# A change to a kernel

A Trainium2 kernel in raw Bass. Each change is traced through the code before it is run; then its result is given, and at the end why.

## The inputs

From the reference program:

~~~python
kernel_name = 'mk_conv_preact_d1_conv_nchw384_946706'
_drawn_inputs = setup_inputs
def setup_inputs(seed: int = 0):
    np.random.seed(seed)
    _w = jnp.asarray
    def _rec_inputs():
        import jax
        import jax.numpy as jnp
        _gk = jax.random.key(seed)
        x = -4.65e-05 + 0.9999 * jax.random.normal(jax.random.fold_in(_gk, 1), (32, 384, 64, 64), jnp.float32)
        return x
    x = _rec_inputs()
    def _L0_conv_setup():
        import jax, jax.numpy as jnp
        from jax import lax
        import numpy as np
        H, W = (64, 64)
        K = 5
        SIGMA = 0.5
        CHAN_PER_POS = 8
        INIT_STRIDE = 16
        BATCH = 32
        def _num_offsets(h, w, s):
            ny = (h - s) // s * 2 + 1
            nx = (w - s) // s * 2 + 1
            return (ny, nx, ny * nx - 1)
        def _displace(x, off_int):
            _, _, _, h, w = x.shape
            def shift_one(xp, dxy):
                dx, dy = (dxy[0], dxy[1])
                ys = jnp.arange(h) - dy
                xs = jnp.arange(w) - dx
                ym = (ys >= 0) & (ys < h)
                xm = (xs >= 0) & (xs < w)
                ysc = jnp.clip(ys, 0, h - 1)
                xsc = jnp.clip(xs, 0, w - 1)
                out = xp[:, :, ysc][:, :, :, xsc]
                return out * (ym[:, None] & xm[None, :]).astype(xp.dtype)
            return jax.vmap(shift_one, in_axes=(1, 0), out_axes=1)(x, off_int)
        key = jax.random.key(seed)
        k1, k2 = jax.random.split(key)
        ny, nx, npos = _num_offsets(H, W, INIT_STRIDE)
        C = npos * CHAN_PER_POS
        x = jax.random.normal(k1, (BATCH, C, H, W), dtype=jnp.float32)
        offs = []
        for ih in range(-(ny // 2), ny // 2 + 1):
            for iw in range(-(nx // 2), nx // 2 + 1):
                if ih == 0 and iw == 0:
                    continue
                offs.append([iw * INIT_STRIDE, ih * INIT_STRIDE])
        offset = jnp.asarray(np.array(offs, dtype=np.float32))
        offset = offset + jax.random.uniform(k2, offset.shape, dtype=jnp.float32, minval=-0.4, maxval=0.4)
        return {'x': x, 'offset': offset}
    _L0_conv_all = _L0_conv_setup()
    _L0_conv_in = {k: v for k, v in _L0_conv_all.items() if k in ('offset', )}
    del _L0_conv_all
    return {
        "x": x,
        "L0_conv_offset": _L0_conv_in["offset"],
    }
def setup_inputs(seed=0):
    import zlib
    import numpy as np
    out = dict(_drawn_inputs(seed))
    spreads = {}
    factors = {}
    for name, (base, spread) in spreads.items():
        noise = np.random.default_rng([zlib.crc32(name.encode()), seed]).standard_normal(out[name].shape)
        drawn = base * np.exp(spread * noise) if base else spread * noise
        out[name] = jnp.asarray(drawn.astype(out[name].dtype))
    for name, factor in factors.items():
        out[name] = (out[name] * factor).astype(out[name].dtype)
    return out
~~~

## The kernel

This version passes the check below.

~~~python
import concourse.bass as bass
from concourse import mybir
from contextlib import ExitStack
F32 = mybir.dt.float32
I32 = mybir.dt.int32
ALU = mybir.AluOpType
ACT = mybir.ActivationFunctionType
AX = mybir.AxisListType
BATCH, CH, HW = 32, 384, 64
P = 128
POSITIONS = 48
B = 2
LANES = 4
R = 4
BLOCKS = HW // R
SUPER = 24
NSUPER = CH // SUPER
Q = SUPER // LANES
POS = 3
QP = Q // POS
GROUPS = 2
QG = Q // GROUPS
ROW = R * HW
STEP = Q * ROW
HALF = QG * ROW
CHUNK = 2 * ROW
CHUNKS = QG
STEPS = BATCH // B
TOTAL = NSUPER * STEPS
SLOTS = 16
PAIR = 2
LEAD = 2
AHEAD = PAIR * (LEAD + 2)
RING = 4
BEHIND = 2
KINDS = R + 1
TAPS = 5
EPS = 1e-5
ROUND = 12582912.0
FAR = 200.0
OUT = 1024.0
def displaced_conv(nc: bass.Bass, x: bass.AP, offset: bass.AP, out: bass.AP):
    def tiled(a):
        return a.rearrange("(m b) (s q a) (h r) w -> m b s (a h) q (r w)", b=B, s=NSUPER, q=Q, a=LANES, r=R)
    x_t, out_t = tiled(x), tiled(out)
    off_row = offset.rearrange("(o p) k -> o (p k)", o=1)
    with ExitStack() as ctx:
        def sb(name, shape, dt=F32):
            return ctx.enter_context(nc.sbuf_tensor(name, shape, dt))
        def sem(name):
            return ctx.enter_context(nc.semaphore(name))
        xin = sb("xin", [P, SLOTS, Q, ROW])
        norm = sb("norm", [P, 2, R, Q * HW])
        y = sb("y", [P, 2, POS, R, LANES, 32])
        stats = sb("stats", [P, RING, PAIR, CHUNKS, 3 * GROUPS])
        summands = sb("summands", [P, PAIR, CHUNKS, 3 * GROUPS])
        both = sb("both", [P, 2, PAIR * GROUPS, 3])
        mean_sq = sb("mean_sq", [P, 2, PAIR * GROUPS])
        minus_mean = sb("minus_mean", [P, 2, PAIR * GROUPS])
        inner = sb("inner", [P, 2, PAIR * GROUPS])
        spread = sb("spread", [P, 2, PAIR * GROUPS])
        var = sb("var", [P, 2, PAIR * GROUPS])
        rstd = sb("rstd", [P, 2, PAIR * GROUPS])
        bias = sb("bias", [P, 2, PAIR * GROUPS])
        mhalf = sb("mhalf", [P, PAIR * GROUPS])
        ones = sb("ones", [P, P])
        next_ay = sb("next_ay", [P, POS, R, P])
        ay = sb("ay", [P, POS, R, P])
        ax = sb("ax", [P, POS, HW])
        lane_i = sb("lane_i", [P, 1], I32)
        lane = sb("lane", [P, 1])
        half_lane = sb("half_lane", [P, 1])
        low_a = sb("low_a", [P, 1])
        low = sb("low", [P, 1])
        image = sb("image", [P, 1])
        same = sb("same", [P, B])
        back = sb("back", [P, 1])
        column_i = sb("column_i", [P, P // B, B], I32)
        column = sb("column", [P, P // B, B])
        grid_i = sb("grid_i", [P, KINDS, HW], I32)
        grid = sb("grid", [P, KINDS, HW])
        src_i = sb("src_i", [P, KINDS], I32)
        src = sb("src", [P, KINDS])
        off = sb("off", [P, POSITIONS, 2])
        offc = sb("offc", [P, POSITIONS, 2])
        rnd_a = sb("rnd_a", [P, POSITIONS, 2])
        rnd = sb("rnd", [P, POSITIONS, 2])
        sub = sb("sub", [P, POSITIONS, 2])
        tap = sb("tap", [P, TAPS, POSITIONS * 2])
        tap_sq = sb("tap_sq", [P, TAPS, POSITIONS * 2])
        tap_e = sb("tap_e", [P, TAPS, POSITIONS * 2])
        tap_sum = sb("tap_sum", [P, POSITIONS, 2])
        tap_inv = sb("tap_inv", [P, POSITIONS, 2])
        shift5 = sb("shift5", [P, POSITIONS, KINDS])
        sub5 = sb("sub5", [P, POSITIONS, KINDS])
        gain = sb("gain", [P, POSITIONS])
        place5 = sb("place5", [P, POSITIONS, KINDS])
        ok_lo = sb("ok_lo", [P, POSITIONS, KINDS])
        ok_hi = sb("ok_hi", [P, POSITIONS, KINDS])
        valid5 = sb("valid5", [P, POSITIONS, KINDS])
        far5 = sb("far5", [P, POSITIONS, KINDS])
        place = sb("place", [P, POSITIONS, KINDS])
        t_int = sb("t_int", [P, POS, KINDS, HW])
        t_full = sb("t_full", [P, POS, KINDS, HW])
        t_isq = sb("t_isq", [P, POS, KINDS, HW])
        t_fsq = sb("t_fsq", [P, POS, KINDS, HW])
        t_exp = sb("t_exp", [P, POS, KINDS, HW])
        t_msk = sb("t_msk", [P, POS, KINDS, HW])
        next_ax = sb("next_ax", [P, POS, HW])
        ps = ctx.enter_context(nc.psum_tensor("ps", [P, 2, LANES, 512], F32))
        SUMS = slice(POS * P, POS * P + PAIR * GROUPS * 9)
        loaded = [sem(f"loaded{i}") for i in range(SLOTS)]
        stored = [sem(f"stored{i}") for i in range(SLOTS)]
        off_loaded = sem("off_loaded")
        bn_done = sem("bn_done")
        summands_free = sem("summands_free")
        copied = sem("copied")
        first_summands = sem("first_summands")
        summands_ready = sem("summands_ready")
        stat_summed = sem("stat_summed")
        first_sums = sem("first_sums")
        sums_ready = sem("sums_ready")
        small = sem("small")
        coef_ready = sem("coef_ready")
        norm0_ready = sem("norm0_ready")
        norm1_ready = sem("norm1_ready")
        norm1_free = sem("norm1_free")
        y_done = sem("y_done")
        y_ready = sem("y_ready")
        x_started = sem("x_started")
        x_done = sem("x_done")
        result0_ready = sem("result0_ready")
        result1_ready = sem("result1_ready")
        consts = sem("consts")
        filled = sem("filled")
        shifts = sem("shifts")
        prep = sem("prep")
        taps_sq = sem("taps_sq")
        taps_exp = sem("taps_exp")
        dist_ready = sem("dist_ready")
        sq_ready = sem("sq_ready")
        exp_ready = sem("exp_ready")
        made = sem("made")
        next_ax_ready = sem("next_ax_ready")
        next_ay_ready = sem("next_ay_ready")
        mats_ready = [sem(f"mats{k}_ready") for k in range(POS)]
        ax_ready = sem("ax_ready")
        block = ctx.enter_context(nc.Block())
        SMALLS = 6
        ADDS = 2
        PAIRS = TOTAL // PAIR
        SPARE = 1
        IOTAS = 2 * LANES + 1 + LANES + 2 * 2
        FILLS = 2
        def run(step):
            def superblock(c, head=False, tail=False):
                for s in range(STEPS):
                    step(c, s, head, tail)
            superblock(0, head=True)
            with nc_engine[0].Fori(1, NSUPER - 1) as c:
                superblock(c)
            superblock(NSUPER - 1, tail=True)
        nc_engine = [None]
        @block.sync
        def _(sync):
            sync.dma_start(off[:, :, :], off_row.to_broadcast([P, 2 * POSITIONS])).then_inc(off_loaded, 16)
            def load(c, s):
                for b in range(B):
                    sync.dma_start(xin[b:P:B, s], x_t[s, b, c]).then_inc(loaded[s], 16)
            for s in range(SLOTS):
                load(0, s)
            with sync.Fori(1, NSUPER) as c:
                for s in range(SLOTS):
                    sync.wait_ge(stored[s], 16 * B * c)
                    load(c, s)
            for s in range(SLOTS):
                sync.wait_ge(stored[s], 16 * B * NSUPER)
        @block.gpsimd
        def _(pool):
            nc_engine[0] = pool
            for a in range(LANES):
                rows = slice(32 * a, 32 * a + 32)
                pool.iota(grid_i[rows, 0:R, :], pattern=[[1, R], [-1, R], [-R, BLOCKS]], base=0,
                          channel_multiplier=R // B).then_inc(consts, 1)
                pool.iota(src_i[rows, 0:R], pattern=[[1, R]], base=0, channel_multiplier=R // B).then_inc(consts, 1)
                pool.iota(lane_i[rows], pattern=[[0, 1]], base=0, channel_multiplier=1).then_inc(consts, 1)
            pool.wait_ge(consts, 3 * LANES)
            pool.iota(column_i[:], pattern=[[0, P // B], [1, B]], base=0, channel_multiplier=0).then_inc(consts, 1)
            pool.wait_ge(consts, 3 * LANES + 1)
            for q in range(QP):
                rows = slice(64 * q, 64 * q + 64)
                pool.iota(grid_i[rows, R:KINDS, :], pattern=[[0, 1], [-1, HW]], base=0,
                          channel_multiplier=1).then_inc(consts, 1)
                pool.iota(src_i[rows, R:KINDS], pattern=[[0, 1]], base=0, channel_multiplier=1).then_inc(consts, 1)
            pool.wait_ge(consts, IOTAS)
            pool.memset(mhalf[:, :], -0.5).then_inc(filled, 1)
            def whole_distances(c):
                if c is 0:
                    pool.wait_ge(shifts, 1)
                else:
                    pool.wait_ge(made, c)
                pool.tensor_tensor(t_int[:], grid[:, None, :, :].to_broadcast([P, POS, KINDS, HW]),
                                   place[:, bass.ds(POS * c, POS), :].unsqueeze(3).to_broadcast([P, POS, KINDS, HW]),
                                   ALU.add).then_inc(dist_ready, 1)
            def full_distances(c):
                pool.wait_ge(dist_ready, 2 * c + 1)
                pool.tensor_tensor(t_full[:], t_int[:],
                                   sub5[:, bass.ds(POS * c, POS), :].unsqueeze(3).to_broadcast([P, POS, KINDS, HW]),
                                   ALU.add).then_inc(dist_ready, 1)
            def column_matrices(c):
                pool.wait_ge(made, c + 1)
                if c is not 0:
                    pool.wait_ge(ax_ready, STEPS * c)
                pool.tensor_tensor(next_ax[:], t_msk[:, :, R, :],
                                   gain[:, bass.ds(POS * c, POS)].unsqueeze(2).to_broadcast([P, POS, HW]),
                                   ALU.mult).then_inc(next_ax_ready, 1)
            def make_summands(pair, j, early=False):
                pool.wait_ge(bn_done, PAIR * CHUNKS * (pair + 1))
                if pair is not 0:
                    pool.wait_ge(stat_summed, pair)
                pool.sem_inc(summands_free, 1)
                source = stats[:, j].rearrange("p t n (g f) -> p (t n g) f", f=3)
                target = summands[:].rearrange("p t n (g f) -> p (t n g) f", f=3)
                pool.tensor_scalar(target[:, :, 1:3], source[:, :, 1:3], 1.0, 0.0, ALU.mult, ALU.add).then_inc(copied, 1)
                pool.wait_ge(copied, pair + 1)
                ready = pool.tensor_tensor(target[:, :, 0:1], source[:, :, 1:2], source[:, :, 1:2], ALU.mult)
                if early:
                    ready.then_inc(first_summands, 1)
                else:
                    ready.then_inc(summands_ready, PAIR)
            def coefficients(pair, v, early=False, used=True):
                mean = both[:, v, :, 1]
                if early:
                    pool.wait_ge(first_sums, pair + 1)
                else:
                    pool.wait_ge(sums_ready, PAIR * (pair - 1))
                if used:
                    pool.wait_ge(norm0_ready, PAIR * (pair - 1))
                    pool.wait_ge(norm1_ready, PAIR * (pair - 1))
                pool.tensor_tensor(mean_sq[:, v], mean, mean, ALU.mult).then_inc(small, 1)
                pool.tensor_scalar(minus_mean[:, v], mean, -1.0, 0.0, ALU.mult, ALU.add).then_inc(small, 1)
                pool.tensor_scalar(inner[:, v], both[:, v, :, 2], 2.0 / CHUNK, EPS, ALU.mult,
                                   ALU.add).then_inc(small, 1)
                pool.wait_ge(small, SMALLS * pair + 3)
                pool.tensor_tensor(spread[:, v], inner[:, v], both[:, v, :, 0], ALU.add).then_inc(small, 1)
                pool.wait_ge(small, SMALLS * pair + 4)
                pool.tensor_tensor(var[:, v], spread[:, v], mean_sq[:, v], ALU.subtract).then_inc(small, 1)
                pool.wait_ge(small, SMALLS * pair + 5)
                pool.tensor_tensor(rstd[:, v], var[:, v], mhalf[:, :], ALU.pow).then_inc(small, 1)
                pool.wait_ge(small, SMALLS * pair + 6)
                pool.tensor_tensor(bias[:, v], minus_mean[:, v], rstd[:, v], ALU.mult).then_inc(coef_ready, 1)
            def normalise(t, s, pair, first=False):
                pool.wait_ge(coef_ready, pair + 1)
                if not first:
                    pool.wait_ge(y_done, t - 1)
                pool.sem_inc(norm1_free, 1)
                cv, col = s // PAIR % 2, GROUPS * (s % PAIR) + 1
                cols = slice(QG * HW, 2 * QG * HW)
                pool.tensor_scalar(norm[:, s % 2, :, cols].rearrange("p r (q w) -> p q r w", w=HW),
                                   xin[:, s, QG:].rearrange("p q (r w) -> p q r w", w=HW),
                                   rstd[:, cv, col:col + 1], bias[:, cv, col:col + 1],
                                   ALU.mult, ALU.add).then_inc(norm1_ready, 1)
            whole_distances(0)
            full_distances(0)
            make_summands(0, 0, early=True)
            coefficients(0, 0, early=True, used=False)
            for s in range(PAIR):
                normalise(s, s, 0, first=True)
            column_matrices(0)
            make_summands(1, 1, early=True)
            coefficients(1, 1, early=True, used=False)
            def step(c, s, head, tail):
                t, p = STEPS * c + s, STEPS // PAIR * c + s // PAIR
                if not (tail and s + PAIR >= STEPS):
                    normalise(t + PAIR, (s + PAIR) % STEPS, STEPS // PAIR * c + (s + PAIR) // PAIR)
                if not (tail and s // PAIR + LEAD >= STEPS // PAIR):
                    if s % PAIR == 0:
                        make_summands(p + LEAD, (s // PAIR + LEAD) % RING)
                    else:
                        coefficients(p + LEAD, (s // PAIR + LEAD) % 2)
                if not tail:
                    if s == 3:
                        whole_distances(c + 1)
                    if s == 5:
                        full_distances(c + 1)
                    if s == 12:
                        column_matrices(c + 1)
            run(step)
        @block.vector
        def _(dve):
            nc_engine[0] = dve
            n = [0]
            def own(ins):
                n[0] += 1
                ins.then_inc(prep, 1)
            def settle():
                dve.wait_ge(prep, n[0])
            def tsc(o, i, s1, s2, op0, op1):
                own(nc.vector.tensor_scalar(o, i, s1, s2, op0, op1))
            def shift_and_fraction():
                dve.wait_ge(consts, IOTAS)
                own(nc.vector.tensor_copy(lane[:], lane_i[:]))
                own(nc.vector.tensor_copy(column[:], column_i[:]))
                own(nc.vector.tensor_copy(grid[:], grid_i[:]))
                own(nc.vector.tensor_copy(src[:], src_i[:]))
                settle()
                tsc(half_lane[:], lane[:], 0.5, -0.25, ALU.mult, ALU.add)
                settle()
                tsc(low_a[:], half_lane[:], ROUND, 0.0, ALU.add, ALU.add)
                settle()
                tsc(low[:], low_a[:], -ROUND, 0.0, ALU.add, ALU.add)
                settle()
                own(nc.vector.scalar_tensor_tensor(out=image[:], in0=low[:], scalar=-2.0, in1=lane[:],
                                                   op0=ALU.mult, op1=ALU.add))
                settle()
                own(nc.vector.tensor_copy(same[:, 1:2], image[:]))
                tsc(same[:, 0:1], image[:], -1.0, 1.0, ALU.mult, ALU.add)
                tsc(back[:], image[:], -float(R // B), 0.0, ALU.mult, ALU.add)
                settle()
                nc.vector.tensor_scalar(ones[:].rearrange("p (n b) -> p n b", b=B), column[:], image[:, 0:1],
                                        1.0 / (CHUNKS * P // B), ALU.is_equal, ALU.mult).then_inc(filled, 1)
                tsc(grid[:, 0:R], grid[:, 0:R], back[:, 0:1], 0.0, ALU.add, ALU.add)
                tsc(src[:, 0:R], src[:, 0:R], back[:, 0:1], 0.0, ALU.add, ALU.add)
                dve.wait_ge(off_loaded, 16)
                tsc(offc[:], off[:], FAR, -FAR, ALU.min, ALU.max)
                settle()
                tsc(rnd_a[:], offc[:], ROUND, 0.0, ALU.add, ALU.add)
                settle()
                tsc(rnd[:], rnd_a[:], -ROUND, 0.0, ALU.add, ALU.add)
                settle()
                own(nc.vector.tensor_tensor(sub[:], offc[:], rnd[:], ALU.subtract))
                for kind in range(KINDS):
                    own(nc.vector.tensor_copy(shift5[:, :, kind], rnd[:, :, 1 if kind < R else 0]))
                settle()
                for kind in range(KINDS):
                    own(nc.vector.tensor_copy(sub5[:, :, kind], sub[:, :, 1 if kind < R else 0]))
                for k in range(TAPS):
                    tsc(tap[:, k, :], sub[:].rearrange("p n k -> p (n k)"), float(k - TAPS // 2), 0.0, ALU.add, ALU.add)
                own(nc.vector.tensor_tensor(place5[:], shift5[:],
                                            src[:, None, :].to_broadcast([P, POSITIONS, KINDS]), ALU.add))
                settle()
                nc.vector.engine_nop().then_inc(taps_sq, 1)
                tsc(ok_lo[:], place5[:], 0.0, 0.0, ALU.is_ge, ALU.add)
                tsc(ok_hi[:], place5[:], float(HW - 1), 0.0, ALU.is_le, ALU.add)
                settle()
                own(nc.vector.tensor_tensor(valid5[:], ok_lo[:], ok_hi[:], ALU.mult))
                settle()
                tsc(far5[:], valid5[:], -OUT, OUT, ALU.mult, ALU.add)
                settle()
                own(nc.vector.tensor_tensor(place[:], shift5[:], far5[:], ALU.add))
                settle()
                nc.vector.engine_nop().then_inc(shifts, 1)
            def gain_sums():
                dve.wait_ge(taps_exp, 1)
                own(nc.vector.tensor_reduce(tap_sum[:].rearrange("p n k -> p (n k)"),
                                            tap_e[:].rearrange("p t m -> p m t"), AX.X, ALU.add))
            def all_gains():
                settle()
                own(nc.vector.reciprocal(tap_inv[:], tap_sum[:]))
                settle()
                own(nc.vector.tensor_tensor(gain[:], tap_inv[:, :, 0], tap_inv[:, :, 1], ALU.mult))
                settle()
            def values(c):
                dve.wait_ge(exp_ready, c + 1)
                if c is not 0:
                    dve.wait_ge(next_ax_ready, c)
                    dve.wait_ge(next_ay_ready, B * c)
                nc.vector.scalar_tensor_tensor(out=t_msk[:].rearrange("p a k w -> p (a k w)"),
                                               in0=t_isq[:].rearrange("p a k w -> p (a k w)"), scalar=4.0,
                                               in1=t_exp[:].rearrange("p a k w -> p (a k w)"),
                                               op0=ALU.is_le, op1=ALU.mult).then_inc(made, 1)
            def swap_rows(c):
                if c is not 0:
                    dve.wait_ge(y_done, STEPS * c)
                dve.wait_ge(next_ay_ready, B * (c + 1))
                for k in range(POS):
                    nc.vector.tensor_copy(ay[:, k], next_ay[:, k]).then_inc(mats_ready[k], STEPS)
            def swap_columns(c):
                dve.wait_ge(next_ax_ready, c + 1)
                if c is not 0:
                    dve.wait_ge(x_done, ADDS * STEPS * c)
                nc.vector.tensor_copy(ax[:], next_ax[:]).then_inc(ax_ready, STEPS)
            def statistics(c, s, n, pair=None):
                if n == 0:
                    dve.wait_ge(loaded[s], 16 * B * (c + 1))
                if pair is not None:
                    if isinstance(pair, int) and pair < RING + LEAD:
                        dve.wait_ge(first_summands, pair - RING + 1)
                    else:
                        dve.wait_ge(summands_ready, PAIR * (pair - RING + 1 - LEAD))
                nc.vector.bn_stats(stats[:, s // PAIR % RING, s % PAIR, n, :],
                                   xin[:, s].rearrange("p (g q) f -> p q f g", g=GROUPS)[:, n]).then_inc(bn_done, 1)
            def sums(pair, v, early=False, read=False):
                if read:
                    dve.wait_ge(coef_ready, pair - 1)
                dve.wait_ge(stat_summed, pair + 1)
                ready = nc.vector.tensor_reduce(
                    both[:, v].rearrange("p (t g) f -> p t (g f)", t=PAIR),
                    ps[:, 0, 3, SUMS].rearrange("p (t n e) -> p t e n", t=PAIR, n=CHUNKS), AX.X, ALU.add)
                if early:
                    ready.then_inc(first_sums, 1)
                else:
                    ready.then_inc(sums_ready, PAIR)
            def add_x(t, s, part):
                dve.wait_ge(x_done, ADDS * t + part + 1)
                if part == 0:
                    at = xin[:, s, 4:6, :]
                    nc.vector.tensor_tensor(at, ps[:, s % 2, 2:4, 0:ROW], at, ALU.add).then_inc(result0_ready, 1)
                else:
                    at = xin[:, s, 0:4, :].rearrange("p (k h) f -> p h k f", h=QP)
                    nc.vector.tensor_tensor(at, ps[:, s % 2, 0:2].rearrange("p h (k f) -> p h k f", k=2), at,
                                            ALU.add).then_inc(result1_ready, 1)
            def all_statistics(s):
                for part in range(CHUNKS):
                    statistics(0, s, part)
            shift_and_fraction()
            nc.vector.engine_nop().then_inc(result0_ready, SPARE)
            nc.vector.engine_nop().then_inc(result1_ready, SPARE)
            all_statistics(0)
            all_statistics(1)
            gain_sums()
            sums(0, 0, early=True)
            all_gains()
            values(0)
            all_statistics(2)
            all_statistics(3)
            swap_columns(0)
            swap_rows(0)
            sums(1, 1, early=True)
            for s in range(2 * PAIR, AHEAD):
                all_statistics(s)
            def step(c, s, head, tail):
                t, p = STEPS * c + s, STEPS // PAIR * c + s // PAIR
                if s == STEPS - PAIR and not tail:
                    swap_rows(c + 1)
                for part in range(ADDS):
                    add_x(t, s, part)
                if s % PAIR == 0:
                    if not (tail and s // PAIR + LEAD >= STEPS // PAIR):
                        sums(p + LEAD, (s // PAIR + LEAD) % 2, read=True)
                else:
                    if s == STEPS - 1 and not tail:
                        swap_columns(c + 1)
                    if not (tail and s + AHEAD >= STEPS):
                        for f in (s - 1 + AHEAD, s + AHEAD):
                            statistics(c + f // STEPS, f % STEPS, 0, p + AHEAD // PAIR if f % PAIR == 0 else None)
                            statistics(c + f // STEPS, f % STEPS, 1)
                            statistics(c + f // STEPS, f % STEPS, 2)
                    if s == 11 and not tail:
                        values(c + 1)
            run(step)
        @block.scalar
        def _(act):
            nc_engine[0] = act
            act.wait_ge(taps_sq, 1)
            nc.scalar.activation(tap_sq[:], tap[:], ACT.Square).then_inc(taps_sq, 1)
            act.wait_ge(taps_sq, 2)
            nc.scalar.activation(tap_e[:], tap_sq[:], ACT.Exp, scale=-2.0).then_inc(taps_exp, 1)
            def square(c, part):
                source, target = ((t_int, t_isq), (t_full, t_fsq))[part]
                act.wait_ge(dist_ready, 2 * c + part + 1)
                nc.scalar.activation(target[:], source[:], ACT.Square).then_inc(sq_ready, 1)
            def exponential(c):
                act.wait_ge(sq_ready, 2 * c + 2)
                nc.scalar.activation(t_exp[:], t_fsq[:], ACT.Exp, scale=-2.0).then_inc(exp_ready, 1)
            def fill_rows(c, part):
                if part == 0:
                    act.wait_ge(made, c + 1)
                    if c is not 0:
                        act.wait_ge(mats_ready[POS - 1], STEPS * c)
                nc.scalar.activation(next_ay[:].rearrange("p n r (m b) -> p n (r m) b", b=B)[:, :, :, part],
                                     t_msk[:, :, 0:R].rearrange("p n r m -> p n (r m)"), ACT.Identity,
                                     scale=same[:, part:part + 1]).then_inc(next_ay_ready, 1)
            def normalise(t, s, pair, first):
                act.wait_ge(coef_ready, pair + 1)
                if not first:
                    act.wait_ge(y_done, t - 1)
                cv, col = s // PAIR % 2, GROUPS * (s % PAIR)
                cols = slice(0, QG * HW)
                nc.scalar.activation(norm[:, s % 2, :, cols].rearrange("p r (q w) -> p q r w", w=HW),
                                     xin[:, s, 0:QG].rearrange("p q (r w) -> p q r w", w=HW),
                                     ACT.Identity, bias=bias[:, cv, col:col + 1],
                                     scale=rstd[:, cv, col:col + 1]).then_inc(norm0_ready, 1)
            def copy_y(t, v, first):
                act.wait_ge(y_done, t + 1)
                if not first:
                    act.wait_ge(x_done, ADDS * (t - 1))
                nc.scalar.activation(y[:, v].rearrange("p k r a m -> p a (k r) m"),
                                     ps[:, v, :, 0:POS * P].rearrange("p a (n m) -> p a n m", m=32),
                                     ACT.Copy).then_inc(y_ready, 1)
            square(0, 0)
            square(0, 1)
            exponential(0)
            act.wait_ge(filled, FILLS)
            for part in range(B):
                fill_rows(0, part)
            for s in range(PAIR):
                normalise(s, s, 0, True)
            def store(c, s, t):
                act.wait_ge(result0_ready, SPARE + t + 1)
                act.wait_ge(result1_ready, SPARE + t + 1)
                for b in range(B):
                    act.dma_start(out_t[s, b, c], xin[b:P:B, s]).then_inc(stored[s], 16)
            def step(c, s, head, tail):
                t = STEPS * c + s
                copy_y(t, s % 2, head and s <= 1)
                if s >= BEHIND:
                    store(c, s - BEHIND, t - BEHIND)
                elif not head:
                    store(c - 1, s - BEHIND + STEPS, t - BEHIND)
                if not (tail and s + PAIR >= STEPS):
                    normalise(t + PAIR, (s + PAIR) % STEPS, STEPS // PAIR * c + (s + PAIR) // PAIR, False)
                if not tail:
                    if s == 5:
                        square(c + 1, 0)
                    if s == 7:
                        square(c + 1, 1)
                    if s == 9:
                        exponential(c + 1)
                    if s == 13:
                        for part in range(B):
                            fill_rows(c + 1, part)
            run(step)
            for s in range(STEPS - BEHIND, STEPS):
                store(NSUPER - 1, s, TOTAL - STEPS + s)
        @block.tensor
        def _(pe):
            def sum_stats():
                nc.tensor.matmul(ps[:, 0, 3, SUMS], ones[:, :],
                                 summands[:].rearrange("p t n s -> p (t n s)"),
                                 start=True, stop=True).then_inc(stat_summed, 1)
            def y_product(k, v):
                for r in range(R):
                    for a in range(LANES):
                        rows = slice(32 * a, 32 * a + 32)
                        last = nc.tensor.matmul(ps[:, v, a, P * k:P * (k + 1)], norm[rows, v, r, P * k:P * (k + 1)],
                                                ay[rows, k, r, :], start=(r == 0), stop=(r == R - 1))
                if k == POS - 1:
                    last.then_inc(y_done, 1)
            def x_products(v):
                for k in (2, 0, 1):
                    for r in range(R):
                        for h, m in ((0, 0), (1, 0), (0, 1), (1, 1)):
                            rows, outs = slice(64 * h, 64 * h + 64), slice(64 * m, 64 * m + 64)
                            at = ROW * (k % 2) + HW * r
                            last = nc.tensor.matmul(ps[outs, v, 2 * (k // 2) + h, at:at + HW],
                                                    y[rows, v, k, r].rearrange("p a m -> p (a m)")[:, outs], ax[rows, k],
                                                    start=True, stop=True)
                    if k > 0:
                        last.then_inc(x_done, 1)
            def begin_even(number):
                pe.wait_ge(norm0_ready, number)
                pe.wait_ge(mats_ready[0], number)
                y_product(0, 0)
            def two_steps(one, more=True, last=False):
                two, three = one + 1, one + 2
                if not isinstance(one, int):
                    two, three = pe.snap(two), pe.snap(three)
                pe.wait_ge(norm1_ready, one)
                pe.wait_ge(mats_ready[1], one)
                y_product(1, 0)
                pe.wait_ge(mats_ready[2], one)
                y_product(2, 0)
                pe.wait_ge(result0_ready, one)
                pe.wait_ge(result1_ready, one)
                pe.wait_ge(norm0_ready, two)
                y_product(0, 1)
                pe.wait_ge(norm1_ready, two)
                y_product(1, 1)
                y_product(2, 1)
                pe.wait_ge(ax_ready, one)
                pe.wait_ge(y_ready, one)
                pe.sem_inc(x_started, 1)
                x_products(0)
                if more:
                    pe.wait_ge(summands_ready, one)
                    pe.wait_ge(result0_ready, two)
                    sum_stats()
                pe.wait_ge(y_ready, two)
                pe.sem_inc(x_started, 1)
                x_products(1)
                if not last:
                    pe.wait_ge(result0_ready, two)
                    pe.wait_ge(result1_ready, two)
                    if more:
                        pe.wait_ge(sums_ready, one)
                    begin_even(three)
            pe.wait_ge(filled, FILLS)
            pe.wait_ge(first_summands, 1)
            sum_stats()
            pe.wait_ge(first_sums, 1)
            pe.wait_ge(first_summands, 2)
            sum_stats()
            pe.wait_ge(first_sums, 2)
            begin_even(1)
            with pe.Fori(1, PAIR * (PAIRS - LEAD) + 1, PAIR) as one:
                two_steps(one)
            for p in range(PAIRS - LEAD, PAIRS):
                two_steps(PAIR * p + 1, more=False, last=p == PAIRS - 1)
_INS = ["x", "L0_conv_offset"]
def kernel(**inputs):
    import numpy as _np
    import concourse.bacc as _bacc
    from concourse import mybir as _mybir
    from concourse.bass_utils import run_bass_kernel_spmd as _run
    nc = _bacc.Bacc("TRN2", target_bir_lowering=False, num_devices=1)
    arrays, args = {}, []
    for name in _INS:
        a = _np.ascontiguousarray(inputs[name])
        arrays[f"in_{name}_dram"] = a
        args.append(nc.dram_tensor(f"in_{name}_dram", a.shape, _mybir.dt.from_np(a.dtype), kind="ExternalInput").ap())
    args.append(nc.dram_tensor("out_dram", (BATCH, CH, HW, HW), F32, kind="ExternalOutput").ap())
    displaced_conv(nc, *args)
    r = _run(nc, [arrays], core_ids=[0])
    return r.results[0]["out_dram"]
~~~

## The check

Each version is built for the chip and then run in the instruction-level simulator with its race detector on. The run must end, and the outputs must be finite and agree with the reference within bounds. A version can fail by a data race, a semaphore race, a deadlock, NaN or inf, wrong values, a read of memory that it has not written, or a refusal by the build. The simulator fills memory that was never written with NaN and refuses most reads of bytes that still belong to an earlier tile. The race detector takes semaphore waits and drains, with what follows from them, as order. Queue order serves between TensorE's matmuls and transposes, except in the row-tile case below; on another engine it does not order a compute instruction's write after an earlier compute instruction's read, whatever the distance. It also counts as data races, when nothing orders them, two engines on one PSUM bank and 32-partition quadrant, reads included; two matmuls from different row tiles of one tiling mode into one bank and quadrant; and two Pool instructions in which different Q7 cores both read or both write the same 16 partitions, the cores being counted from each operand's start partition. A wait on an engine's compute instruction covers its earlier compute instructions. Most reads of SBUF or PSUM bytes last written under another tensor's name are refused, padding included.

## Change 1, to the kernel above

~~~diff
--- before.py
+++ after.py
@@ -64,7 +64,6 @@
         bias = sb("bias", [P, 2, PAIR * GROUPS])
         mhalf = sb("mhalf", [P, PAIR * GROUPS])
         ones = sb("ones", [P, P])
-        next_ay = sb("next_ay", [P, POS, R, P])
         ay = sb("ay", [P, POS, R, P])
         ax = sb("ax", [P, POS, HW])
         lane_i = sb("lane_i", [P, 1], I32)
@@ -106,7 +105,6 @@
         t_fsq = sb("t_fsq", [P, POS, KINDS, HW])
         t_exp = sb("t_exp", [P, POS, KINDS, HW])
         t_msk = sb("t_msk", [P, POS, KINDS, HW])
-        next_ax = sb("next_ax", [P, POS, HW])
         ps = ctx.enter_context(nc.psum_tensor("ps", [P, 2, LANES, 512], F32))
         SUMS = slice(POS * P, POS * P + PAIR * GROUPS * 9)
         loaded = [sem(f"loaded{i}") for i in range(SLOTS)]
@@ -127,6 +125,7 @@
         norm1_free = sem("norm1_free")
         y_done = sem("y_done")
         y_ready = sem("y_ready")
+        last_lane_ready = sem("last_lane_ready")
         x_started = sem("x_started")
         x_done = sem("x_done")
         result0_ready = sem("result0_ready")
@@ -141,8 +140,6 @@
         sq_ready = sem("sq_ready")
         exp_ready = sem("exp_ready")
         made = sem("made")
-        next_ax_ready = sem("next_ax_ready")
-        next_ay_ready = sem("next_ay_ready")
         mats_ready = [sem(f"mats{k}_ready") for k in range(POS)]
         ax_ready = sem("ax_ready")
         block = ctx.enter_context(nc.Block())
@@ -210,10 +207,10 @@
             def column_matrices(c):
                 pool.wait_ge(made, c + 1)
                 if c is not 0:
-                    pool.wait_ge(ax_ready, STEPS * c)
-                pool.tensor_tensor(next_ax[:], t_msk[:, :, R, :],
+                    pool.wait_ge(x_done, ADDS * STEPS * c)
+                pool.tensor_tensor(ax[:], t_msk[:, :, R, :],
                                    gain[:, bass.ds(POS * c, POS)].unsqueeze(2).to_broadcast([P, POS, HW]),
-                                   ALU.mult).then_inc(next_ax_ready, 1)
+                                   ALU.mult).then_inc(ax_ready, STEPS)
             def make_summands(pair, j, early=False):
                 pool.wait_ge(bn_done, PAIR * CHUNKS * (pair + 1))
                 if pair is not 0:
@@ -269,21 +266,24 @@
             column_matrices(0)
             make_summands(1, 1, early=True)
             coefficients(1, 1, early=True, used=False)
+            make_summands(2, 2)
             def step(c, s, head, tail):
                 t, p = STEPS * c + s, STEPS // PAIR * c + s // PAIR
                 if not (tail and s + PAIR >= STEPS):
                     normalise(t + PAIR, (s + PAIR) % STEPS, STEPS // PAIR * c + (s + PAIR) // PAIR)
-                if not (tail and s // PAIR + LEAD >= STEPS // PAIR):
-                    if s % PAIR == 0:
-                        make_summands(p + LEAD, (s // PAIR + LEAD) % RING)
+                if s % PAIR == 1:
+                    if not (tail and s // PAIR + LEAD >= STEPS // PAIR):
+                        coefficients(p + LEAD, (s // PAIR + LEAD) % 2)
+                    if not (tail and s // PAIR + LEAD + 1 >= STEPS // PAIR):
+                        make_summands(p + LEAD + 1, (s // PAIR + LEAD + 1) % RING)
                     else:
-                        coefficients(p + LEAD, (s // PAIR + LEAD) % 2)
+                        pool.engine_nop().then_inc(summands_ready, PAIR)
                 if not tail:
                     if s == 3:
                         whole_distances(c + 1)
                     if s == 5:
                         full_distances(c + 1)
-                    if s == 12:
+                    if s == STEPS - 1:
                         column_matrices(c + 1)
             run(step)
         @block.vector
@@ -363,23 +363,12 @@
             def values(c):
                 dve.wait_ge(exp_ready, c + 1)
                 if c is not 0:
-                    dve.wait_ge(next_ax_ready, c)
-                    dve.wait_ge(next_ay_ready, B * c)
+                    dve.wait_ge(ax_ready, STEPS * c)
+                    dve.wait_ge(mats_ready[POS - 1], STEPS * c)
                 nc.vector.scalar_tensor_tensor(out=t_msk[:].rearrange("p a k w -> p (a k w)"),
                                                in0=t_isq[:].rearrange("p a k w -> p (a k w)"), scalar=4.0,
                                                in1=t_exp[:].rearrange("p a k w -> p (a k w)"),
                                                op0=ALU.is_le, op1=ALU.mult).then_inc(made, 1)
-            def swap_rows(c):
-                if c is not 0:
-                    dve.wait_ge(y_done, STEPS * c)
-                dve.wait_ge(next_ay_ready, B * (c + 1))
-                for k in range(POS):
-                    nc.vector.tensor_copy(ay[:, k], next_ay[:, k]).then_inc(mats_ready[k], STEPS)
-            def swap_columns(c):
-                dve.wait_ge(next_ax_ready, c + 1)
-                if c is not 0:
-                    dve.wait_ge(x_done, ADDS * STEPS * c)
-                nc.vector.tensor_copy(ax[:], next_ax[:]).then_inc(ax_ready, STEPS)
             def statistics(c, s, n, pair=None):
                 if n == 0:
                     dve.wait_ge(loaded[s], 16 * B * (c + 1))
@@ -390,17 +379,25 @@
                         dve.wait_ge(summands_ready, PAIR * (pair - RING + 1 - LEAD))
                 nc.vector.bn_stats(stats[:, s // PAIR % RING, s % PAIR, n, :],
                                    xin[:, s].rearrange("p (g q) f -> p q f g", g=GROUPS)[:, n]).then_inc(bn_done, 1)
-            def sums(pair, v, early=False, read=False):
+            def sums(pair, v, early=False, read=False, evicted=None):
                 if read:
                     dve.wait_ge(coef_ready, pair - 1)
                 dve.wait_ge(stat_summed, pair + 1)
+                if evicted is not None:
+                    dve.wait_ge(y_ready, evicted)
                 ready = nc.vector.tensor_reduce(
                     both[:, v].rearrange("p (t g) f -> p t (g f)", t=PAIR),
-                    ps[:, 0, 3, SUMS].rearrange("p (t n e) -> p t e n", t=PAIR, n=CHUNKS), AX.X, ALU.add)
+                    ps[:, pair if early else 0, :, SUMS].rearrange("p a (t n e) -> p t e a n", t=PAIR, n=CHUNKS),
+                    AX.XY, ALU.add)
                 if early:
                     ready.then_inc(first_sums, 1)
                 else:
                     ready.then_inc(sums_ready, PAIR)
+            def copy_last_lane(t):
+                dve.wait_ge(y_done, t + 1)
+                nc.vector.tensor_copy(y[:, 1].rearrange("p k r a m -> p a (k r) m")[:, LANES - 1],
+                                      ps[:, 1, LANES - 1, 0:POS * P].rearrange("p (n m) -> p n m", m=32)
+                                      ).then_inc(last_lane_ready, PAIR)
             def add_x(t, s, part):
                 dve.wait_ge(x_done, ADDS * t + part + 1)
                 if part == 0:
@@ -415,7 +412,6 @@
                     statistics(0, s, part)
             shift_and_fraction()
             nc.vector.engine_nop().then_inc(result0_ready, SPARE)
-            nc.vector.engine_nop().then_inc(result1_ready, SPARE)
             all_statistics(0)
             all_statistics(1)
             gain_sums()
@@ -424,28 +420,33 @@
             values(0)
             all_statistics(2)
             all_statistics(3)
-            swap_columns(0)
-            swap_rows(0)
             sums(1, 1, early=True)
-            for s in range(2 * PAIR, AHEAD):
-                all_statistics(s)
+            nc.vector.engine_nop().then_inc(result1_ready, SPARE)
+            def pair_statistics(c, s, p, reduced):
+                for f in (s, s + 1):
+                    for part in range(CHUNKS):
+                        if reduced and f > s and part == CHUNKS - 1:
+                            reduced()
+                        statistics(c + f // STEPS, f % STEPS, part, p if f == s and part == 0 else None)
+            pair_statistics(0, 4, None, None)
+            pair_statistics(0, 6, None, lambda: sums(LEAD, LEAD % 2, read=True, evicted=1))
             def step(c, s, head, tail):
                 t, p = STEPS * c + s, STEPS // PAIR * c + s // PAIR
-                if s == STEPS - PAIR and not tail:
-                    swap_rows(c + 1)
+                if s % PAIR == 0:
+                    copy_last_lane(t + 1)
                 for part in range(ADDS):
                     add_x(t, s, part)
-                if s % PAIR == 0:
-                    if not (tail and s // PAIR + LEAD >= STEPS // PAIR):
-                        sums(p + LEAD, (s // PAIR + LEAD) % 2, read=True)
-                else:
-                    if s == STEPS - 1 and not tail:
-                        swap_columns(c + 1)
+                if s % PAIR == 1:
+                    reduced = None
+                    if not (tail and s // PAIR + LEAD + 1 >= STEPS // PAIR):
+                        def reduced():
+                            sums(p + LEAD + 1, (s // PAIR + LEAD + 1) % 2, read=True, evicted=t + PAIR)
+                    else:
+                        nc.vector.engine_nop().then_inc(sums_ready, PAIR)
                     if not (tail and s + AHEAD >= STEPS):
-                        for f in (s - 1 + AHEAD, s + AHEAD):
-                            statistics(c + f // STEPS, f % STEPS, 0, p + AHEAD // PAIR if f % PAIR == 0 else None)
-                            statistics(c + f // STEPS, f % STEPS, 1)
-                            statistics(c + f // STEPS, f % STEPS, 2)
+                        pair_statistics(c, s - 1 + AHEAD, p + AHEAD // PAIR, reduced)
+                    elif reduced:
+                        reduced()
                     if s == 11 and not tail:
                         values(c + 1)
             run(step)
@@ -463,14 +464,14 @@
             def exponential(c):
                 act.wait_ge(sq_ready, 2 * c + 2)
                 nc.scalar.activation(t_exp[:], t_fsq[:], ACT.Exp, scale=-2.0).then_inc(exp_ready, 1)
-            def fill_rows(c, part):
-                if part == 0:
+            def fill_rows(c, k):
+                if k == 0:
                     act.wait_ge(made, c + 1)
-                    if c is not 0:
-                        act.wait_ge(mats_ready[POS - 1], STEPS * c)
-                nc.scalar.activation(next_ay[:].rearrange("p n r (m b) -> p n (r m) b", b=B)[:, :, :, part],
-                                     t_msk[:, :, 0:R].rearrange("p n r m -> p n (r m)"), ACT.Identity,
-                                     scale=same[:, part:part + 1]).then_inc(next_ay_ready, 1)
+                for part in range(B):
+                    filled_k = nc.scalar.activation(ay[:, k].rearrange("p r (m b) -> p (r m) b", b=B)[:, :, part],
+                                                    t_msk[:, k, 0:R].rearrange("p r m -> p (r m)"), ACT.Identity,
+                                                    scale=same[:, part:part + 1])
+                filled_k.then_inc(mats_ready[k], STEPS)
             def normalise(t, s, pair, first):
                 act.wait_ge(coef_ready, pair + 1)
                 if not first:
@@ -482,20 +483,22 @@
                                      ACT.Identity, bias=bias[:, cv, col:col + 1],
                                      scale=rstd[:, cv, col:col + 1]).then_inc(norm0_ready, 1)
             def copy_y(t, v, first):
+                lanes = LANES - v
                 act.wait_ge(y_done, t + 1)
                 if not first:
                     act.wait_ge(x_done, ADDS * (t - 1))
-                nc.scalar.activation(y[:, v].rearrange("p k r a m -> p a (k r) m"),
-                                     ps[:, v, :, 0:POS * P].rearrange("p a (n m) -> p a n m", m=32),
+                nc.scalar.activation(y[:, v].rearrange("p k r a m -> p a (k r) m")[:, 0:lanes],
+                                     ps[:, v, 0:lanes, 0:POS * P].rearrange("p a (n m) -> p a n m", m=32),
                                      ACT.Copy).then_inc(y_ready, 1)
             square(0, 0)
             square(0, 1)
             exponential(0)
             act.wait_ge(filled, FILLS)
-            for part in range(B):
-                fill_rows(0, part)
-            for s in range(PAIR):
-                normalise(s, s, 0, True)
+            fill_rows(0, 0)
+            normalise(0, 0, 0, True)
+            fill_rows(0, 1)
+            fill_rows(0, 2)
+            normalise(1, 1, 0, True)
             def store(c, s, t):
                 act.wait_ge(result0_ready, SPARE + t + 1)
                 act.wait_ge(result1_ready, SPARE + t + 1)
@@ -508,6 +511,9 @@
                     store(c, s - BEHIND, t - BEHIND)
                 elif not head:
                     store(c - 1, s - BEHIND + STEPS, t - BEHIND)
+                if s == STEPS - 1 and not tail:
+                    for k in range(POS):
+                        fill_rows(c + 1, k)
                 if not (tail and s + PAIR >= STEPS):
                     normalise(t + PAIR, (s + PAIR) % STEPS, STEPS // PAIR * c + (s + PAIR) // PAIR, False)
                 if not tail:
@@ -517,18 +523,21 @@
                         square(c + 1, 1)
                     if s == 9:
                         exponential(c + 1)
-                    if s == 13:
-                        for part in range(B):
-                            fill_rows(c + 1, part)
             run(step)
+            act.wait_ge(norm0_ready, TOTAL)
+            act.sem_inc(norm0_ready, 1)
+            act.wait_ge(mats_ready[0], TOTAL)
+            act.sem_inc(mats_ready[0], 1)
             for s in range(STEPS - BEHIND, STEPS):
                 store(NSUPER - 1, s, TOTAL - STEPS + s)
         @block.tensor
         def _(pe):
-            def sum_stats():
-                nc.tensor.matmul(ps[:, 0, 3, SUMS], ones[:, :],
-                                 summands[:].rearrange("p t n s -> p (t n s)"),
-                                 start=True, stop=True).then_inc(stat_summed, 1)
+            def sum_stats(v):
+                for a in range(LANES):
+                    rows = slice(32 * a, 32 * a + 32)
+                    last = nc.tensor.matmul(ps[:, v, a, SUMS], ones[rows, :],
+                                            summands[rows].rearrange("p t n s -> p (t n s)"), start=True, stop=True)
+                last.then_inc(stat_summed, 1)
             def y_product(k, v):
                 for r in range(R):
                     for a in range(LANES):
@@ -552,13 +561,13 @@
                 pe.wait_ge(norm0_ready, number)
                 pe.wait_ge(mats_ready[0], number)
                 y_product(0, 0)
-            def two_steps(one, more=True, last=False):
-                two, three = one + 1, one + 2
-                if not isinstance(one, int):
-                    two, three = pe.snap(two), pe.snap(three)
+            def two_steps(one):
+                two, three = pe.snap(one + 1), pe.snap(one + 2)
                 pe.wait_ge(norm1_ready, one)
                 pe.wait_ge(mats_ready[1], one)
                 y_product(1, 0)
+                pe.wait_ge(summands_ready, one)
+                sum_stats(0)
                 pe.wait_ge(mats_ready[2], one)
                 y_product(2, 0)
                 pe.wait_ge(result0_ready, one)
@@ -569,34 +578,26 @@
                 y_product(1, 1)
                 y_product(2, 1)
                 pe.wait_ge(ax_ready, one)
+                pe.wait_ge(sums_ready, one)
                 pe.wait_ge(y_ready, one)
                 pe.sem_inc(x_started, 1)
                 x_products(0)
-                if more:
-                    pe.wait_ge(summands_ready, one)
-                    pe.wait_ge(result0_ready, two)
-                    sum_stats()
+                pe.wait_ge(last_lane_ready, one)
                 pe.wait_ge(y_ready, two)
                 pe.sem_inc(x_started, 1)
                 x_products(1)
-                if not last:
-                    pe.wait_ge(result0_ready, two)
-                    pe.wait_ge(result1_ready, two)
-                    if more:
-                        pe.wait_ge(sums_ready, one)
-                    begin_even(three)
+                pe.wait_ge(result0_ready, two)
+                pe.wait_ge(result1_ready, two)
+                begin_even(three)
             pe.wait_ge(filled, FILLS)
             pe.wait_ge(first_summands, 1)
-            sum_stats()
+            sum_stats(0)
             pe.wait_ge(first_sums, 1)
+            begin_even(1)
             pe.wait_ge(first_summands, 2)
-            sum_stats()
-            pe.wait_ge(first_sums, 2)
-            begin_even(1)
-            with pe.Fori(1, PAIR * (PAIRS - LEAD) + 1, PAIR) as one:
+            sum_stats(1)
+            with pe.Fori(1, TOTAL + 1, PAIR) as one:
                 two_steps(one)
-            for p in range(PAIRS - LEAD, PAIRS):
-                two_steps(PAIR * p + 1, more=False, last=p == PAIRS - 1)
 _INS = ["x", "L0_conv_offset"]
 def kernel(**inputs):
     import numpy as _np
~~~

### Trace

1. Hunks in order.
 - `next_ay`, `next_ax` and their semaphores go; `last_lane_ready` is new.
 - `column_matrices` writes `ax` directly, waits on `x_done`, and moves to s == 15.
 - Pool: `make_summands(2, 2)` joins the preamble; odd steps do `coefficients` then the next `make_summands`, or an `engine_nop`.
 - DVE: `values` waits on `ax_ready` and `mats_ready`; both swaps go; `sums` reads four banks and waits on `y_ready`; `copy_last_lane` is new; the `result1_ready` nop moves; `pair_statistics` holds the reduction.
 - ACT: `fill_rows` writes `ay` per k at s == 15; `copy_y` leaves lane 3 of odd steps; two closing `sem_inc`.
 - PE: `sum_stats(v)` is four 32-row matmuls; one loop covers all 128 pairs.

2. Values of `sum_stats(v)`. Row group a contracts partitions 32a..32a+31 into bank 4v+a, columns 384 to 419. `sums` views these as `p t e a n`, sizes 2, 6, 4, 3, and reduces a and n with `AX.XY`. That is four free dimensions, and the output `p t (g f)` is 2 by 6. The total over a is the old 128-row sum. Do row tiles share a bank? Row tile a goes to bank a here and in `y_product`, so no bank sees two row tiles of that mode.

3. Accumulation bits. `sum_stats(0)` runs between `y_product(1, 0)` and `y_product(2, 0)`. The Trainium skill's PSUM page says a first matmul clears the bits of the whole bank. The k = 1 groups have ended at r = 3 and k = 2 opens with its own start, so no open group loses its bits.

4. Can `x_products(0)` destroy sums not yet read? ROW is 256, so k = 0 and 1 fill columns 0..511 of banks 0 and 1, SUMS included. The line `pe.wait_ge(sums_ready, one)` stands before them. Preamble `sums(2)` raises it to 2 for one = 1; step 1 raises it to 4 for one = 3; step 253 gives 2 + 2·127 = 256 for one = 255. Tail nops at s = 11, 13, 15 replace reductions whose sums nobody needs.

5. Bank conflict during `sums`: PE fills banks 0..3 with `y_product(2, 0)` after `stat_summed`, and ACT reads them in `copy_y`. `dve.wait_ge(y_ready, evicted)` uses 1 in the preamble and t+2 at odd t: `copy_y(t+1)` has finished, hence k = 2 too. The next access by PE to those banks is behind `sums_ready`. For the early pair 1 the banks are 4..7; `y_product(0, 1)` waits `result1_ready >= 1`, whose nop now follows `sums(1, 1, early=True)`. For pair 0, `first_sums >= 1` precedes `begin_even(1)`.

6. Does the preamble hang? DVE runs `sums(0)`, `values(0)`, statistics 2 and 3, then `sums(1)`. PE's `begin_even(1)` needs `norm0_ready` 1 and `mats_ready[0]` 1, both following `sums(0)` and `values(0)`. Then `sum_stats(1)` needs `first_summands` 2, from bn_done 12. `make_summands(2, 2)` needs bn_done 18, supplied by `pair_statistics(0, 4)`, and `stat_summed` 2. Preamble `sums(2)` needs `stat_summed` 3, `coef_ready` 1 and `y_ready` 1. These come from `two_steps(1)` and ACT step 0, neither of which needs more from DVE. It advances.

7. Does a middle odd step hang, say t = 15? DVE waits for `y_ready` 17. That needs `begin_even(17)`: `result0_ready` and `result1_ready` 16, so `add_x(14)`; `norm0_ready` 17, given by `normalise(16)` at ACT step 14; `mats_ready[0]` 17, given by ACT at step 15 after `values(1)` at s = 11. `summands_ready` 17 comes from Pool step 15's pair 10, which gives 18; its bn_done 66 was met at DVE step 13. `coefficients(9)` uses sums from step 13. No arrow leads back to DVE step 15.

8. Removing the staging buffers: is `ay` rewritten under PE? ACT at s = 15 has passed `act.wait_ge(y_done, t + 1)` = 16, after the last k = 2 matmul of step 15. `mats_ready[k]` rises by 16 on the second of two ACT writes, and PE waits 17. Is `ax` rewritten under PE? Pool waits `x_done` 32, all of steps 0..15, and PE waits `ax_ready` 17 before its next use. Pool has already issued `normalise(17)` and the summands that PE wants, so that wait can be met.

9. `t_msk` reuse: `values(1)` waits `ax_ready` 16 and `mats_ready[2]` 16, covering both readers, since the k = 2 fill comes last on ACT. Pool's `ax` write precedes any read under that name. Gain is ordered before `made`, because DVE settles it before `values(0)`.

10. `copy_last_lane(t+1)`: it reads bank 7 while ACT reads banks 4..6, and writes different bytes of `y[:, 1]`. Could PE still read old `y[:, 1]`? `y_done >= t+2` follows the earlier `x_products(1)` on PE, and the skill's TensorE page states that matmuls complete in program order. `x_products(1)` waits `last_lane_ready` (2, 4, ...) and `y_ready` two. It stands before `add_x(t)`, but the needed `y_product(·, 1)` asks only for `add_x(t-1)`, so there is no cycle.

11. Ring and summands: statistics for pair 6 wait `summands_ready` 2, pair 2's copy, which frees slot 2. `make_summands(pair)` waits `stat_summed >= pair`, so PE has read the old values. `sums` at parity v waits `coef_ready >= pair - 1`, covering the readers of `both`. `coefficients(p+2)` waits `sums_ready` 2(p+1), exactly `sums(p+2)`.

12. End: the last trip has one = 255 and `begin_even(257)`. ACT waits `norm0_ready` 256, then adds 1; likewise `mats_ready[0]`, whose 16 fills give 256. Both semaphores rise from ACT only, after its earlier increments are seen, so no threshold can be met by a rival. `result0_ready` and `result1_ready` 256 mean `add_x(254)` has freed bank group 0. The extra product reads written norm and `ay` and nothing rewrites them. Tail `sum_stats` rereads written summands.

13. Tail DVE: s = 7 has statistics and pair 6 of that superblock; s = 9 takes `elif reduced` for pair 7; s = 11 is the first nop. Pool's last `make_summands` is also s = 9, so the counts agree.

14. No fault is forecast. The riskiest access is the four-bank reduction beside PE and ACT, closed by `dve.wait_ge(y_ready, evicted)` and `pe.wait_ge(sums_ready, one)`. Some doubt remains about the builder accepting the `AX.XY` reduction over four free dimensions.

Verdict before the run: it passes the check (chance of passing: 84 in 100).

### Result

The version passed the check. It also gave the right result on a Trainium2 chip.

## Why change 1 passed

A near version deadlocked:

~~~text
DeadlockException: Deadlock detected!
simulate(): machine quiescent with 40 timeline(s) still parked — deadlock:
  Core 0: PL waits for PE, PE waits for PL.
  The program has branches, so an instruction said to be still to come may never run.
  Core 0: PL is stuck at I-1177 (EventSemaphore, just before kernel.py:256): y_done (Sem146) is 252 and must be >= 253. PE I-2835 (Matmult, kernel.py:542) ad
~~~

From that version to this one:

~~~diff
--- before.py
+++ after.py
@@ -277,4 +277,6 @@
                     if not (tail and s // PAIR + LEAD + 1 >= STEPS // PAIR):
                         make_summands(p + LEAD + 1, (s // PAIR + LEAD + 1) % RING)
+                    else:
+                        pool.engine_nop().then_inc(summands_ready, PAIR)
                 if not tail:
                     if s == 3:
@@ -285,5 +287,4 @@
                         column_matrices(c + 1)
             run(step)
-            pool.engine_nop().then_inc(summands_ready, PAIR * LEAD)
         @block.vector
         def _(dve):
@@ -441,4 +442,6 @@
                         def reduced():
                             sums(p + LEAD + 1, (s // PAIR + LEAD + 1) % 2, read=True, evicted=t + PAIR)
+                    else:
+                        nc.vector.engine_nop().then_inc(sums_ready, PAIR)
                     if not (tail and s + AHEAD >= STEPS):
                         pair_statistics(c, s - 1 + AHEAD, p + AHEAD // PAIR, reduced)
~~~

It could most easily have broken at the superblock's tail, where `two_steps` still waits on every trip but Pool and DVE have no more statistics. Before `y_product(2, 0)`, trip `one` = 253 needs `pe.wait_ge(summands_ready, one)`.

Pool's count: 2 from `make_summands(2, 2)`, then 2 per odd step. The last `make_summands` is at s = 9 (t = 249), giving 2 + 2·125 = 252. In this version the `else` nop at s = 11 makes it 254, before Pool reaches s = 12.

In the near version the 4 replacement increments stood after `run(step)`. At t = 252 Pool's `normalise(254)` waits `y_done` >= 253, whose increment is the last matmul of `y_product(2, 0)`, queued behind that PE wait. The message matches: `y_done` is 252, "PL waits for PE, PE waits for PL". The PE wait is inferred; the printed message does not name it.

DVE's added nop serves the same trip: without it `sums_ready` stops at 252, short of 253, so the near version would next stop there (not run). The deciding rule is in the code: an increment queued behind a wait that depends on it cannot release it. Four-bank reads are kept apart by `evicted` and the `sums_ready` wait.

The trace in hindsight. The forecast was right. Steps 4 and 13 decided it: they place the tail replacements at s = 11, 13, 15 and find the last `make_summands` at s = 9. Step 7 rightly tested the odd-step wait at t = 15, but no step ran the same loop for Pool at t = 252, where `summands_ready` must be 253 before `y_done` can be. Step 13's "the counts agree" leaves that count unwritten; it is 254 after s = 11.

Step 6 is right in its conclusion but too wide in one sentence: `coef_ready` 1 comes from Pool's `coefficients(0, 0)`, and only the part of `two_steps(1)` before its `sums_ready` wait needs no more from DVE, since that wait and the later `last_lane_ready` wait are met by DVE. The pass settles step 14's doubt about the `AX.XY` reduction, which built and ran, in the simulator and on the chip.

To carry over. When a peeled tail is folded into a uniform loop whose waits continue, count each semaphore at the first trip without a real producer, and check that the replacement increment is issued before its own engine waits on that trip's result.
